# A change to a kernel

A Trainium2 kernel in raw Bass. Each change is traced through the code before it is run; then its result is given, and at the end why.

## The inputs

From the reference program:

~~~python
kernel_name = 'mk_cond_seq_d4_seqx_r8_0c1cfa'
~~~

The reference program's inputs, by name, type and shape:

~~~text
x: float32 [2, 512, 128]
cond_1024: float32 [2, 128]
fside_1x1xSxS_0: float32 [1, 1, 512, 512]
L0_cond_norm_g: float32 [128]
L0_cond_norm_b: float32 [128]
L0_cond_Wq: float32 [128, 128]
L0_cond_bq: float32 [128]
L0_cond_Wk: float32 [128, 128]
L0_cond_bk: float32 [128]
L0_cond_Wv: float32 [128, 128]
L0_cond_bv: float32 [128]
L0_cond_emb_W: float32 [128, 256]
L0_cond_emb_b: float32 [256]
L0_cond_sn_g: float32 [128]
L0_cond_sn_b: float32 [128]
L0_cond_out_W: float32 [128, 128]
L0_cond_out_b: float32 [128]
L1_cond_ada_w: float32 [128, 768]
L1_cond_ada_b: float32 [768]
L1_cond_ssm_w1: float32 [128, 128]
L1_cond_ssm_b1: float32 [128]
L1_cond_ssm_w2: float32 [128, 128]
L1_cond_ssm_b2: float32 [128]
L1_cond_ff_w1: float32 [128, 256]
L1_cond_ff_b1: float32 [256]
L1_cond_ff_w2: float32 [256, 128]
L1_cond_ff_b2: float32 [128]
L2_cond_norm1_g: float32 [128]
L2_cond_norm1_b: float32 [128]
L2_cond_Wq: float32 [128, 128]
L2_cond_Wk: float32 [128, 128]
L2_cond_Wv: float32 [128, 128]
L2_cond_Wo: float32 [128, 128]
L2_cond_norm2_g: float32 [128]
L2_cond_norm2_b: float32 [128]
L2_cond_W1: float32 [128, 512]
L2_cond_W2: float32 [512, 128]
L2_cond_ada_W: float32 [128, 768]
L2_cond_ada_b: float32 [768]
L3_cond_qkv_w: float32 [384, 128]
L3_cond_q_bias: float32 [128]
L3_cond_v_bias: float32 [128]
L3_cond_scale_mul: float32 [1, 16, 1, 1]
L3_cond_proj_w: float32 [128, 128]
L3_cond_proj_b: float32 [128]
L3_cond_fc1_w: float32 [512, 128]
L3_cond_fc1_b: float32 [512]
L3_cond_fc2_w: float32 [128, 512]
L3_cond_fc2_b: float32 [128]
L3_cond_ada_w: float32 [768, 128]
L3_cond_ada_b: float32 [768]
~~~

## The kernel

This version passes the check below. Parts that the changes do not touch are left out, as marked.

~~~python
from contextlib import ExitStack
import numpy as np
import concourse.bass as bass
from concourse import mybir
ALU = mybir.AluOpType
ACT = mybir.ActivationFunctionType
AX = mybir.AxisListType
F32 = mybir.dt.float32
F32R = mybir.dt.float32r
P = 128
B, T, H, DH = 2, 512, 16, 8
TT = T // P
HG = 4
NG = B * H // HG
NE = NG * HG * TT
GB = H // HG
SP = 32
ROLES = 4
SHIFT_ROLE = 3
RING = 3
LN_SCALE, ROOT_LN_SCALE = 2.0 ** 16, 2.0 ** 8
WARM = (8, 0, 4)
NPROB = 16
BOUND, BIAS_RANGE = 60.0, 80.0
BANKS = 3
LAG = 26
LN_EPS = [1e-5, 1e-5, 1e-6, 1e-6, 1e-5, 1e-5, 1e-6, 1e-6]
NLN = len(LN_EPS)
LN_STATE = [0, None, 1, 2, 3, 4, 5, 6]
SHIFTED = (0, 4, 6)
NMOD = 20
NUP = 7
NO_BIAS = (3, 4)
W_LOADS = [
    [("ones", 128), ("center", 128), ("cond", 2), ("scales", 16), ("vec", 100)],
    [("mod0", 256), ("ident", 128), ("blocks", 128), ("l0_q", 128),
     ("l0_k", 128), ("l0_v", 128), ("l0_bq", 128), ("l0_bv", 128), ("l0_o", 128)],
    [("mod", 18 * 128), ("l1_a", 128), ("l1_b", 128), ("l1_c", 256), ("l1_d", 256)],
    [("cos", 512), ("sin", 512), ("qcos", 512), ("qsin", 512), ("l2_q", 128), ("l2_qr", 128), ("l2_k", 128),
     ("l2_kr", 128), ("l2_v", 128), ("l2_o", 512), ("sumsel", HG), ("sumwide", 128), ("l2_a", 512), ("l2_b", 512)],
    [("l3_q", 128), ("l3_k", 128), ("l3_v", 128), ("l3_bv", 128), ("l3_o", 512), ("l3_a", 512), ("l3_b", 512)],
]
NHID = 11
VEC = {}
_at = 0
for _name, _n in [("modb", NMOD), ("g", 2 * NLN), ("b", 2 * NLN), ("outb", 2 * NUP), ("eps", NLN), ("bk", 1),
                  ("hidden", NHID), ("l3_bq", 1), ("scale", 1)]:
    VEC[_name] = _at
    _at += _n
NVEC = 100
MLPS = [
    (2, 1, "l1_a", "l1_b", 0, ACT.Gelu, 1),
    (3, 2, "l1_c", "l1_d", 1, ACT.Gelu_apprx_tanh, 2),
    (5, 4, "l2_a", "l2_b", 3, ACT.Gelu, 4),
    (7, 4, "l3_a", "l3_b", 7, ACT.Gelu_apprx_tanh, 6),
]
MLPS_BLOCKS = {m[2]: m[1] for m in MLPS}
def build(nc, xT, loads, bias_q, bias_k, rows_q, rows_k, out):
    ctx = ExitStack()
    with ctx:
        def sb(name, shape, dt=F32):
            return ctx.enter_context(nc.sbuf_tensor(name, shape, dt))
        def sem(name):
            return ctx.enter_context(nc.semaphore(name))
        wt, load_of = {}, {}
        tiles = []
        for n, cols in enumerate(W_LOADS):
            tile = sb(f"weights{n}", [P, sum(c for _, c in cols)])
            tiles.append(tile)
            at = 0
            for name, c in cols:
                wt[name] = tile[:, at:at + c]
                load_of[name] = n
                at += c
        vec = wt["vec"]
        ones, center_w, ident, blocks, sumsel = wt["ones"], wt["center"], wt["ident"], wt["blocks"], wt["sumsel"]
        state = [sb(f"state{k}", [P, B, T]) for k in range(2)]
        state_b = sb("state_b", [P, B, T])
        xc = sb("xc", [P, B, T])
        sq = sb("sq", [P, B, T])
        lnv = sb("lnv", [P, B, T])
        rstd = sb("rstd", [P, B, T])
        xn = sb("xn", [P, B, T])
        xm = sb("xm", [P, B, T])
        hid = sb("hid", [P, 4, B, T])
        silc = sb("silc", [P, 2])
        mods = sb("mods", [P, NMOD, B])
        scale1 = sb("scale1", [P, NLN - 1, B])
        ln_a = sb("ln_a", [P, NLN, B])
        ln_t = sb("ln_t", [P, NLN - 1, B])
        ln_b = sb("ln_b", [P, NLN, B])
        hid_b = sb("hid_b", [P, NHID, B])
        gate = sb("gate", [P, NUP, B])
        gate_b = sb("gate_b", [P, NUP, B])
        qs = sb("qs", [P, B, T])
        qd = hid[:, 0]
        qe = hid[:, 1]
        qp = hid[:, 2]
        qmx = sb("qmx", [P, B, TT * H])
        qsum = sb("qsum", [P, B, TT * H])
        kmx = sb("kmx", [P, B, 4])
        ke = hid[:, 3]
        ktok = lnv
        vtok = sq
        qT = rstd
        ysb = qs
        silh = xc
        qh = [hid[:, t].bitcast(F32R) for t in range(2)]
        ql = [hid[:, 2 + t].bitcast(F32R) for t in range(2)]
        vx = sb("vx", [P, NG, TT, HG, SP])
        qg = [sb(f"qg{u}", [P, T], F32R) for u in range(RING)]
        kg = [sb(f"kg{u}", [P, HG, T], F32R) for u in range(RING)]
        diag = sb("diag", [P, T])
        mx = [sb(f"mx{u}", [P, TT * HG]) for u in range(2)]
        nmx = [sb(f"nmx{u}", [P, TT, 2, HG], F32R) for u in range(2)]
        mrow = [sb(f"mrow{u}", [HG * 2, T], F32R) for u in range(2)]
        prob = [sb(f"prob{n}", [P, 2, T]) for n in range(NPROB // 2)]
        osb = [sb(f"osb{u}", [P, T]) for u in range(2)]
        inv = [sb(f"inv{u}", [P, TT * HG]) for u in range(2)]
        onorm = hid[:, :, :, :].rearrange("p a b t -> p (a b) t")
        junk = [sb(f"junk{n}", [P, T]) for n in range(2)]
        ctxm = junk[0][:, 0:B * P].rearrange("p (b n) -> p b n", b=B)
        bq_sb = wt["mod"][:, 0:TT * T].rearrange("p (q n) -> p q n", q=TT)
        bk_all = sb("bias_k", [P, TT, T])
        bk_sb = [bk_all[:, t, :] for t in range(TT)]
        qmul = sb("qmul", [P, 3])
        warm = sb("warm", [P, T], mybir.dt.bfloat16)
        flag = sb("flag", [1, 1], mybir.dt.int32)
        smax = sb("smax", [1, 3])
        bmax = sb("bmax", [P, TT])
        bmin = sb("bmin", [P, TT])
        brange = sb("brange", [P, TT])
        over = sb("over", [P, 1])
        over_all = sb("over_all", [P, 1])
        scratch = {(a, t): nc.dram_tensor(f"split_{t}{a}", [NG * HG * DH, ROLES, T], F32).ap()
                   for a in range(2) for t in "qk"}
        ps = ctx.enter_context(nc.psum_tensor("ps", [P, 8, T], F32))
        ld_x = [sem(f"ld_x{b}") for b in range(B)]
        ld_w = [sem(f"ld_w{n}") for n in range(len(W_LOADS))]
        ld_bq, ld_bk = sem("ld_bias_q"), sem("ld_bias_k")
        s_silc, s_modmm, s_mod, s_modok = sem("silu_cond"), sem("mod_products"), sem("mod_steps"), sem("mods_ready")
        s_x, s_xb = sem("x_ready"), sem("x_plus_bias")
        s_xc, s_sq, s_var, s_lnv, s_rstd, s_xnn, s_ln = (
            sem(n) for n in ("ln_centered", "ln_square", "ln_var", "ln_log", "ln_rstd", "ln_scaled", "ln_out"))
        s_hbmm, s_hb = sem("hidden_bias_products"), sem("hidden_bias")
        s_m1, s_hid, s_m2 = sem("mlp_first"), sem("mlp_hidden"), sem("mlp_second")
        s_q0, s_k0, s_v0 = sem("l0_q"), sem("l0_k"), sem("l0_v")
        s_qstep, s_qd, s_qe, s_qp = sem("l0_q_steps"), sem("l0_q_shifted"), sem("l0_q_exp"), sem("l0_q_probs")
        s_kstep, s_kb, s_ke = sem("l0_k_steps"), sem("l0_k_shift"), sem("l0_k_exp")
        s_vtok, s_ktT, s_ktok, s_ctx, s_ctxm, s_qTp, s_qT, s_y, s_ysb, s_silh, s_o0 = (
            sem(n) for n in ("l0_v_ready", "l0_k_turned", "l0_k_tokens", "l0_ctx", "l0_ctx_ready", "l0_q_turned",
                             "l0_q_features", "l0_y", "l0_y_ready", "l0_silu", "l0_out"))
        s_rows = sem("rows_written")
        s_warm = sem("warm_zeros")
        s_ones, s_qmul = sem("ones_rows"), sem("scale_clipped")
        att = []
        for a in range(3):
            att.append({n: sem(f"{n}{a}") for n in (
                "stage0", "stage1", "stage2", "b_raw", "b_exp", "pv", "o_copied", "o_spread",
                "o_norm") + (("bias_exp", "dv_biased", "gp_biased", "o_sum", "o_inv") if a == 2 else
                             ("mrow_in0", "mrow_in1", "a_score", "a_max", "nm_hi", "nm_lo", "m_turned", "m_row", "o_log", "o_rec"))})
            if a == 1:
                att[a]["b_score"] = sem("b_score1")
            if a < 2:
                att[a] |= {n: sem(f"{n}{a}") for n in (
                    "qkv", "rot", "qsum", "hi", "lo", "split_w0", "split_w1", "split_w2", "v_mm", "v_ready", "proj", "t1", "t2", "qf",
                    "nrm", "q_scale", "ln")}
        BOUNDED = 2
        s_flag0, s_over, s_flag, s_bmax, s_bshift, s_bdiag, s_bspread, s_bks = (
            sem(n) for n in ("flag_steps", "over_bounds_summed", "flag", "bias_max", "bias_shifted", "bias_diag",
                             "bias_shift_spread", "bias_k_shifted"))
        s_out = sem("out_written")
        def w(name, a=0, n=P):
            return wt[name][:, a:a + n]
        def prob_of(e):
            return prob[e % NPROB // 2][:, e % 2, :]
        def out_bank(v, i):
            return 6 + i % 2 if v == BOUNDED else 6
        def turn_bank(v, i):
            return 6 + i % 2 if v == BOUNDED else 7
        def v1(name, k=0):
            return vec[:, VEC[name] + k:VEC[name] + k + 1]
        def x_ready(eng, k, b):
            if k == 0:
                eng.wait_ge(ld_x[b], 16)
            else:
                eng.wait_ge(s_x, 2 * (k - 1) + b + 1)
        def loaded(eng, name):
            eng.wait_ge(ld_w[load_of[name]], 16)
        def nth(n, b):
            return 2 * n + b + 1
        def by_bound(eng, program):
            eng.wait_ge(s_flag, 1)
            unbounded = eng.value_load(flag[0:1, 0:1], min_val=0, max_val=1)
            with eng.If(unbounded == 0):
                program(BOUNDED)
            with eng.Else():
                program(1)
        mlp_base, at = [], 0
        for m in MLPS:
            mlp_base.append(at)
            at += 2 * m[1]
        up_of_mlp = {m[6]: n for n, m in enumerate(MLPS)}
        block = ctx.enter_context(nc.Block())
        @block.sync
        def _(sp):
            sp.dma_start(state[0][:, 0, :], xT[:, 0, :]).then_inc(ld_x[0], 16)
            sp.dma_start(tiles[0][:], loads[0]).then_inc(ld_w[0], 16)
            sp.dma_start(state[0][:, 1, :], xT[:, 1, :]).then_inc(ld_x[1], 16)
            for n in range(1, len(W_LOADS)):
                sp.dma_start(tiles[n][:], loads[n]).then_inc(ld_w[n], 16)
            sp.dma_start(bk_all[:], bias_k).then_inc(ld_bk, 16)
            sp.wait_ge(s_modmm, 1)
            sp.dma_start(bq_sb, bias_q).then_inc(ld_bq, 16)
            for a in range(2):
                for t, rows in (("q", rows_q), ("k", rows_k)):
                    sp.dma_start(scratch[a, t][:, SHIFT_ROLE, :], rows).then_inc(s_rows, 16)
            for a in range(2):
                s = att[a]
                def send(piece):
                    b, rows = ((0, slice(0, SP)), (0, slice(SP, P)), (1, slice(0, P)))[piece]
                    count = rows.stop - rows.start
                    done = att[a][f"split_w{piece}"]
                    for t in range(2):
                        dst = scratch[a, "qk"[t]][b * P + rows.start:b * P + rows.stop]
                        sp.wait_ge(att[a]["hi"], 2 * b + t + 1)
                        sp.dma_start((dst[:, 0:2, :], dst[:, 0:3:2, :])[t],
                                     qh[t][rows, b, :].bitcast(F32).unsqueeze(1).to_broadcast([count, 2, T])).then_inc(done, 16)
                        sp.wait_ge(att[a]["lo"], 2 * b + t + 1)
                        sp.dma_start(dst[:, 2 - t, :], ql[t][rows, b, :].bitcast(F32)).then_inc(done, 16)
                def groups(v):
                    s = att[v]
                    def stage(i):
                        if i >= RING:
                            sp.wait_ge(s["b_raw"], 16 * (i - RING + 1))
                        if i in (0, 1, GB):
                            sp.wait_ge(att[a][f"split_w{(0, 1, GB).index(i)}"], 16 * 4)
                        done = s[f"stage{i % RING}"]
                        sp.dma_start(qg[i % RING][:].bitcast(F32),
                                     scratch[a, "q"][i * SP:(i + 1) * SP].rearrange("d r n -> (d r) n")).then_inc(done, 16)
                        for j in range(HG):
                            rows = slice(SP * j, SP * (j + 1))
                            sp.dma_start(kg[i % RING][rows, j, :].bitcast(F32), scratch[a, "k"][(i * HG + j) * DH:(i * HG + j + 1) * DH].rearrange("d r n -> (d r) n")
                                         ).then_inc(done, 16)
                    def stage_m(i):
                        sp.wait_ge(s["m_row"], i + 1)
                        for t in range(2):
                            sp.dma_start(qg[i % RING][SHIFT_ROLE + ROLES * t::SP, :].bitcast(F32),
                                         mrow[i % 2][t * HG:(t + 1) * HG, :].bitcast(F32)).then_inc(s[f"mrow_in{i % 2}"], 16)
# ... lines 250 to 272 left out
        def _(pe):
            mm = nc.tensor.matmul
            def keep_warm(count, bank):
                for _ in range(count):
                    mm(ps[:, bank, :], warm[:, 0:P], warm[:], start=True, stop=True)
            def center(n, b):
                if LN_STATE[n] is None:
                    pe.wait_ge(s_ysb, b + 1)
                    src = ysb
                else:
                    x_ready(pe, LN_STATE[n], b)
                    src = state[LN_STATE[n] % 2]
                mm(ps[:, b, :], center_w, src[:, b, :], start=True, stop=True).then_inc(s_xc, 1)
            def variance(n, b):
                pe.wait_ge(s_sq, nth(n, b))
                mm(ps[:, 2 + b, :], ones, sq[:, b, :], start=True, stop=True).then_inc(s_var, 1)
            def norm(n):
                for b in range(B):
                    center(n, b)
                for b in range(B):
                    variance(n, b)
            def mlp_first(m, b, j):
                n, nb, w1 = MLPS[m][0:3]
                c = b * nb + j
                if j == 0:
                    pe.wait_ge(s_ln, nth(n, b))
                if c >= 4:
                    pe.wait_ge(s_hid, mlp_base[m] + c - 3)
                mm(ps[:, 4 + c % 4, :], w(w1, j * P), xm[:, b, :], start=True, stop=True).then_inc(s_m1, 1)
            def mlp_second(m):
                _, nb, _, w2, _, _, _ = MLPS[m]
                def term(b, j):
                    pe.wait_ge(s_hid, mlp_base[m] + b * nb + j + 1)
                    return mm(ps[:, b, :], w(w2, j * P), hid[:, j, b, :], start=(j == 0), stop=(j == nb - 1))
                return term
            def branch_and_norm(terms, term, done, n, following=None):
                for j in range(terms):
                    last = term(0, j)
                last.then_inc(done, 1)
                for j in range(terms):
                    if j == 1 and n is not None:
                        center(n, 0)
                    if j == 2 and n is not None:
                        variance(n, 0)
                    last = term(1, j)
                last.then_inc(done, 1)
                if n is None:
                    return
                if terms == 1:
                    center(n, 0)
                if terms == 2:
                    variance(n, 0)
                center(n, 1)
                if terms == 1:
                    variance(n, 0)
                if following is not None:
                    mlp_first(following, 0, 0)
                variance(n, 1)
            def mlp(m, n, begun=0, following=None):
                nb = MLPS[m][1]
                for c in range(begun, 2 * nb):
                    mlp_first(m, c // nb, c % nb)
                branch_and_norm(nb, mlp_second(m), s_m2, n, following)
            def attention(a):
                s = att[a]
                def softmax(v):
                    s = att[v]
                    ring = 2 * BANKS if v == BOUNDED else BANKS
                    def a_block(n):
                        i, qt, j = n // 16, n % 16 // 4, n % 4
                        if n % 16 == 0:
                            pe.wait_ge(s[f"stage{i % RING}"], (1 + HG) * 16 * (i // RING + 1))
                        if n >= BANKS:
                            pe.wait_ge(s["a_max"], n - BANKS + 1)
                        mm(ps[:, BANKS + n % BANKS, :], qg[i % RING][:, qt * P:(qt + 1) * P], kg[i % RING][:, j, :],
                           start=True, stop=True).then_inc(s["a_score"], 1)
                    def turn_max(i):
                        pe.wait_ge(s["nm_lo"], i + 1)
                        if i >= 1:
                            pe.wait_ge(s["m_row"], i)
                        if i >= 3:
                            pe.wait_ge(s["o_log"], i - 2)
                        for qt in range(TT):
                            last = nc.tensor.transpose(ps[0:2 * HG, 7, qt * P:(qt + 1) * P],
                                                       nmx[i % 2][:, qt, :, :].rearrange("p t j -> p (t j)").bitcast(F32),
                                                       ident)
                        last.then_inc(s["m_turned"], 1)
                    def score(e):
                        i, kt, j = e // 16, e % 16 // 4, e % 4
                        if e % 16 == 0:
                            if v == BOUNDED:
                                pe.wait_ge(s[f"stage{i % RING}"], (1 + HG) * 16 * (i // RING + 1))
                            else:
                                pe.wait_ge(s[f"mrow_in{i % 2}"], 32 * (i // 2 + 1))
                        if e >= ring:
                            pe.wait_ge(s["b_exp"], e - ring + 1)
                        mm(ps[:, e % ring, :], kg[i % RING][:, j, kt * P:(kt + 1) * P], qg[i % RING][:],
                           start=True, stop=True).then_inc(s["b_raw"], 1)
                    def values(n):
                        i, kt = n // TT, n % TT
                        if v == BOUNDED:
                            pe.wait_ge(s["dv_biased"], 3 * (n + 1))
                            pe.wait_ge(s["gp_biased"], n + 1)
                        else:
                            pe.wait_ge(s["b_exp"], 4 * n + 4)
                        if kt == 0:
                            pe.wait_ge(att[a]["v_ready"], TT * (1 + i // GB))
                            if v == BOUNDED and i >= 2:
                                pe.wait_ge(s["o_norm"], i - 1)
                            if v != BOUNDED and i >= 1:
                                pe.wait_ge(s["o_copied"], i)
                        for j in range(HG):
                            last = mm(ps[SP * j:SP * (j + 1), out_bank(v, i), :], vx[:, i, kt, j, :], prob_of(4 * n + j),
                                      start=(kt == 0), stop=(kt == TT - 1))
                        last.then_inc(s["pv"], 1)
                    def turn_sums(i):
                        pe.wait_ge(s["o_copied"], i + 1)
                        for qt in range(TT):
                            last = mm(ps[:, turn_bank(v, i), qt * HG:(qt + 1) * HG], osb[i % 2][:, qt * P:(qt + 1) * P], sumsel,
                                      start=True, stop=True)
                        last.then_inc(s["o_sum"], 1)
                    def spread_sums(i):
                        pe.wait_ge(s["o_copied"], i + 1)
                        if i >= 1:
                            pe.wait_ge(s["o_log"], i)
                        pe.wait_ge(s["m_row"], min(i + 3, NG))
                        mm(ps[:, 7, :], wt["sumwide"], osb[i % 2][:], start=True, stop=True).then_inc(s["o_spread"], 1)
                    def spread(i):
                        pe.wait_ge(s["o_inv"], i + 1)
                        for qt in range(TT):
                            for j in range(HG):
                                wide = inv[i % 2][:, qt * HG + j:qt * HG + j + 1].to_broadcast([P, SP])
                                last = mm(ps[SP * j:SP * (j + 1), turn_bank(v, i), qt * P:(qt + 1) * P], wide, ident, start=True, stop=True)
                        last.then_inc(s["o_spread"], 1)
                    pe.wait_ge(att[a]["rot"], (8, 2)[a])
                    pe.wait_ge(att[a]["qf"], 4)
                    pe.wait_ge(att[a]["v_ready"], B * TT)
                    if v != BOUNDED:
                        for n in range(LAG):
                            if n == 20:
                                turn_max(0)
                            a_block(n)
                    back = 13 if v == BOUNDED else ring + 3
                    for e in range(NE + back - 2):
                        i = e // 16
                        if e < NE:
                            score(e)
                        if v != BOUNDED and e + LAG < NE:
                            a_block(e + LAG)
                        if e >= back and (e - back) % 4 == 0:
                            values((e - back) // 4)
                        if v != BOUNDED and e % 16 == 9 and i + 1 < NG:
                            turn_max(i + 1)
                        if v == 0 and e == NE - 8:
                            pe.wait_ge(s_bdiag, TT)
                            mm(ps[:, BANKS, :], ones, diag[:], start=True, stop=True).then_inc(s_bspread, 1)
                            pe.wait_ge(s_flag0, 3)
                            mm(ps[:, BANKS + 1, 0:1], ones, over_all[:], start=True, stop=True).then_inc(s_over, 1)
                        if v != BOUNDED and e % 16 == 13 and 1 <= i < NG:
                            spread_sums(i - 1)
                        if v == BOUNDED and e % 16 == 3 and 2 <= i:
                            turn_sums(i - 2)
                        if v == BOUNDED and e % 16 == 7 and 2 <= i:
                            spread(i - 2)
                    keep_warm(WARM[2], 5)
                    if v == BOUNDED:
                        turn_sums(NG - 1)
                        spread(NG - 1)
                    else:
                        spread_sums(NG - 1)
                    def project(b, g):
                        pe.wait_ge(s["o_norm"], b * GB + g + 1)
                        return mm(ps[:, b, :], w(("l2_o", "l3_o")[a], g * P), onorm[:, b * GB + g, :],
                                  start=(g == 0), stop=(g == GB - 1))
                    branch_and_norm(GB, project, att[a]["proj"], (5, 7)[a], following=(2, 3)[a])
                if a == 0:
                    for b in range(B):
                        pe.wait_ge(s_ln, nth(4, b))
                        if b == 0:
                            loaded(pe, "l2_q")
                        for n, name in enumerate(("l2_q", "l2_qr", "l2_k", "l2_kr")):
                            if b:
                                pe.wait_ge(s["rot"], n + 1)
                            mm(ps[:, 4 + n, :], w(name), xm[:, b, :], start=True, stop=True).then_inc(s["qkv"], 1)
                        for t in range(TT):
                            last = mm(ps[:, b, t * P:(t + 1) * P], xm[:, b, t * P:(t + 1) * P], w("l2_v"),
                                      start=True, stop=True)
                        last.then_inc(s["v_mm"], 1)
                else:
                    for b in range(B):
                        pe.wait_ge(s_ln, nth(6, b))
                        for n, name in enumerate(("l3_q", "l3_k")):
                            mm(ps[:, 4 + 2 * b + n, :], w(name), xm[:, b, :], start=True, stop=True).then_inc(s["qkv"], 1)
                        for t in range(TT):
                            last = mm(ps[:, b, t * P:(t + 1) * P], xm[:, b, t * P:(t + 1) * P], w("l3_v"),
                                      start=True, stop=True)
                        last.then_inc(s["v_mm"], 1)
                        for n in range(2 * b, 2 * b + 2):
                            pe.wait_ge(s["t1"], n + 1)
                            if n >= 2:
                                pe.wait_ge(s["t2"], n - 1)
                            mm(ps[:, 2 + n % 2, :], blocks, (xc, sq)[n % 2][:, n // 2, :],
                               start=True, stop=True).then_inc(s["qsum"], 1)
                if a == 0:
                    softmax(0)
                else:
                    by_bound(pe, softmax)
            pe.wait_ge(s_warm, 1)
            keep_warm(WARM[0], 7)
            loaded(pe, "ones")
            pe.wait_ge(s_silc, 1)
            norm(0)
            loaded(pe, "l0_q")
            for b in range(B):
                pe.wait_ge(s_ln, nth(0, b))
                for t in range(TT):
                    last = mm(ps[:, 4 + b, t * P:(t + 1) * P], xm[:, b, t * P:(t + 1) * P], w("l0_q"), start=True, stop=True)
                last.then_inc(s_q0, 1)
                for t in range(TT):
                    last = mm(ps[:, b, t * P:(t + 1) * P], xm[:, b, t * P:(t + 1) * P], w("l0_v"), start=True, stop=True)
                last.then_inc(s_v0, 1)
                mm(ps[:, 2 + b, :], w("l0_k"), xm[:, b, :], start=True, stop=True).then_inc(s_k0, 1)
            for j in range(NMOD):
                if j == 2:
                    loaded(pe, "mod")
                wj = w("mod0", j * P) if j < 2 else w("mod", (j - 2) * P)
                last = mm(ps[:, 7, 2 * j:2 * j + 2], wj, silc[:], start=True, stop=True)
            last.then_inc(s_modmm, 1)
            pe.wait_ge(s_mod, 1)
            for b in range(B):
                pe.wait_ge(s_ke, b + 1)
                for t in range(TT):
                    last = nc.tensor.transpose(ps[:, 6 + b, t * P:(t + 1) * P], ke[:, b, t * P:(t + 1) * P], ident)
                last.then_inc(s_ktT, 1)
            for b in range(B):
                pe.wait_ge(s_ktok, b + 1)
                pe.wait_ge(s_vtok, b + 1)
                for t in range(TT):
                    last = mm(ps[:, b, 0:P], ktok[:, b, t * P:(t + 1) * P], vtok[:, b, t * P:(t + 1) * P],
                              start=(t == 0), stop=(t == TT - 1))
                last.then_inc(s_ctx, 1)
            for b in range(B):
                pe.wait_ge(s_qp, b + 1)
                for t in range(TT):
                    last = nc.tensor.transpose(ps[:, 4 + b, t * P:(t + 1) * P], qp[:, b, t * P:(t + 1) * P], ident)
                last.then_inc(s_qTp, 1)
            for b in range(B):
                pe.wait_ge(s_qT, b + 1)
                pe.wait_ge(s_ctxm, b + 1)
                mm(ps[:, 2 + b, :], ctxm[:, b, :], qT[:, b, :], start=True, stop=True).then_inc(s_y, 1)
            norm(1)
            pe.wait_ge(s_modok, 6)
            for n, _, w1, _, first, _, _ in MLPS:
                loaded(pe, w1)
                for j in range(MLPS_BLOCKS[w1]):
                    c = first + j
                    last = mm(ps[:, 7, 2 * c:2 * c + 2], w(w1, j * P), ln_b[:, n, :], start=True, stop=True)
            last.then_inc(s_hbmm, 1)
            def l0_out(b, _):
                pe.wait_ge(s_silh, b + 1)
                return mm(ps[:, b, :], w("l0_o"), silh[:, b, :], start=True, stop=True)
            keep_warm(WARM[1], 2)
            branch_and_norm(1, l0_out, s_o0, 2)
            mlp(0, 3)
            mlp(1, 4)
            attention(0)
            mlp(2, 6, begun=1)
            loaded(pe, "l3_q")
            attention(1)
            mlp(3, None, begun=1)
        @block.vector
        def _(dv):
            V = nc.vector
            V.memset(warm[:], 0.0).then_inc(s_warm, 1)
            def norm(n, b):
                dv.wait_ge(s_rstd, nth(n, b))
                dv.wait_ge(s_xc, nth(n, b))
                if n in SHIFTED:
                    V.scalar_tensor_tensor(out=xn[:, b, :], in0=ps[:, b, :], scalar=ln_a[:, n, b:b + 1],
                                           in1=rstd[:, b, :], op0=ALU.mult, op1=ALU.mult).then_inc(s_xnn, 1)
                    dv.wait_ge(s_xnn, nth(SHIFTED.index(n), b))
                    V.tensor_scalar(xm[:, b, :], xn[:, b, :], ln_b[:, n, b:b + 1], None, ALU.add).then_inc(s_ln, 1)
                else:
                    V.scalar_tensor_tensor(out=xm[:, b, :], in0=ps[:, b, :], scalar=ln_a[:, n, b:b + 1],
                                           in1=rstd[:, b, :], op0=ALU.mult, op1=ALU.mult).then_inc(s_ln, 1)
            def update(k, b, ready, base):
                dv.wait_ge(ready, base + b + 1)
                if k in NO_BIAS:
                    x_ready(dv, k, b)
                    src = state[k % 2]
                else:
                    dv.wait_ge(s_xb, [0, 1, 2, None, None, 3, 4][k] * 2 + b + 1)
                    src = state_b
                V.scalar_tensor_tensor(out=state[(k + 1) % 2][:, b, :], in0=ps[:, b, :], scalar=gate[:, k, b:b + 1],
                                       in1=src[:, b, :], op0=ALU.mult, op1=ALU.add).then_inc(s_x, 1)
            def update_and_norm(k, ready, base, n):
                for b in range(B):
                    update(k, b, ready, base)
                for b in range(B):
                    if n is not None:
                        norm(n, b)
            def split_pair(s, b, t, src, ready, count):
                dv.wait_ge(ready, count)
                dv.wait_ge(s["hi"], 2 * b + t + 1)
                V.tensor_tensor(ql[t][:, b, :], src, qh[t][:, b, :].bitcast(F32), ALU.subtract).then_inc(s["lo"], 1)
            def attention(a):
                s = att[a]
                if a == 0:
                    for b in range(B):
                        for t in range(2):
                            dst = xn[:, b, :] if t == 0 else junk[b][:]
                            for n in range(2 * t, 2 * t + 2):
                                name, turned = (("qcos", xc), ("qsin", sq), ("cos", lnv), ("sin", rstd))[n]
                                dv.wait_ge(s["qkv"], 4 * b + n + 1)
                                V.tensor_tensor(turned[:, b, :], ps[:, 4 + n, :], wt[name], ALU.mult).then_inc(s["rot"], 1)
                            dv.wait_ge(s["rot"], 4 * b + 2 * t + 2)
                            x1, x2 = ((xc, sq), (lnv, rstd))[t]
                            V.tensor_tensor(dst, x1[:, b, :], x2[:, b, :], ALU.add).then_inc(s["qf"], 1)
                        for t in range(2):
                            split_pair(s, b, t, xn[:, b, :] if t == 0 else junk[b][:], s["qf"], 2 * b + t + 1)
                else:
                    def values(b):
                        dv.wait_ge(s["v_mm"], b + 1)
                        if b == 0:
                            dv.wait_ge(att[0]["pv"], NE // HG)
                        for t in range(TT):
                            V.tensor_tensor(vx[:, b * GB:(b + 1) * GB, t, :, 0:DH],
                                            ps[:, b, t * P:(t + 1) * P].rearrange("p (g j d) -> p g j d", g=GB, j=HG),
                                            wt["l3_bv"].rearrange("p (g j d) -> p g j d", g=GB, j=HG),
                                            ALU.add).then_inc(s["v_ready"], 1)
                    for b in range(B):
                        for t in range(2):
                            dv.wait_ge(s["qsum"], 2 * b + t + 1)
                            V.tensor_scalar((lnv, rstd)[t][:, b, :], ps[:, 2 + t, :], 1e-24, None,
                                            ALU.max).then_inc(s["t2"], 1)
                        if b == 0:
                            dv.wait_ge(s["q_scale"], 1)
                            V.tensor_scalar(qmul[:, 2:3], qmul[:, 1:2], ROOT_LN_SCALE, None, ALU.mult).then_inc(s["q_scale"], 1)
                            dv.wait_ge(s["q_scale"], 2)
                        for t in range(2):
                            n = 2 * b + t
                            dv.wait_ge(s["nrm"], n + 1)
                            if t == 0:
                                dv.wait_ge(s["rot"], b + 1)
                            src = xn[:, b, :] if t == 0 else ps[:, 5 + 2 * b, :]
                            V.scalar_tensor_tensor(out=(xn, qs)[t][:, b, :], in0=src,
                                                   scalar=(qmul[:, 2:3], ROOT_LN_SCALE)[t], in1=(lnv, rstd)[t][:, b, :],
                                                   op0=ALU.mult, op1=ALU.mult).then_inc(s["qf"], 1)
                        for t in range(2):
                            split_pair(s, b, t, (xn, qs)[t][:, b, :], s["qf"], 2 * b + t + 1)
                        values(b)
                def softmax(v):
                    s = att[v]
                    def maximum(n):
                        i, c = n // 16, n % 16
                        dv.wait_ge(s["a_score"], n + 1)
                        dst = mx[i % 2][:, c:c + 1]
                        bank = ps[:, BANKS + n % BANKS, :]
                        if v == 0:
                            V.tensor_reduce(dst, bank, AX.X, ALU.max).then_inc(s["a_max"], 1)
                        else:
                            if n >= 2:
                                dv.wait_ge(s["a_max"], n - 1)
                            V.tensor_tensor_reduce(junk[n % 2][:], bank, bq_sb[:, c // 4, :], 1.0, -3e38,
                                                   ALU.add, ALU.max, dst).then_inc(s["a_max"], 1)
                        if c == 15:
                            dv.wait_ge(s["a_max"], n + 1)
                            if i >= 2:
                                dv.wait_ge(s["m_turned"], i - 1)
                            m = mx[i % 2][:].rearrange("p (q j) -> p q j", q=TT)
                            V.tensor_scalar(nmx[i % 2][:, :, 0, :], m, -1.0, None, ALU.mult).then_inc(s["nm_hi"], 1)
                            dv.wait_ge(s["nm_hi"], i + 1)
                            V.scalar_tensor_tensor(out=nmx[i % 2][:, :, 1, :], in0=m, scalar=-1.0,
                                                   in1=nmx[i % 2][:, :, 0, :].bitcast(F32), op0=ALU.mult,
                                                   op1=ALU.subtract).then_inc(s["nm_lo"], 1)
                    def invert(i):
                        dv.wait_ge(s["o_sum"], i + 1)
                        if i >= 2:
                            dv.wait_ge(s["o_spread"], i - 1)
                        V.reciprocal(inv[i % 2][:], ps[:, turn_bank(v, i), 0:TT * HG]).then_inc(s["o_inv"], 1)
                    def normalise(i):
                        if v == BOUNDED:
                            dv.wait_ge(s["o_spread"], i + 1)
                            by = ps[:, turn_bank(v, i), :]
                        else:
                            dv.wait_ge(s["o_rec"], i + 1)
                            by = rstd[:, i % 2, :]
                        V.tensor_tensor(onorm[:, i, :], osb[i % 2][:], by, ALU.mult).then_inc(s["o_norm"], 1)
                    def add_bias(e):
                        bank = ps[:, e % BANKS, :]
                        dv.wait_ge(s["b_raw"], e + 1)
                        V.tensor_tensor(bank, bank, bk_sb[e % 16 // 4], ALU.add).then_inc(s["b_score"], 1)
                    if v != BOUNDED:
                        for n in range(NE):
                            maximum(n)
                            if v == 1 and n >= LAG:
                                add_bias(n - LAG)
                            if n % 16 == 8 and n // 16 >= 3:
                                normalise(n // 16 - 3)
                        for e in range(NE - LAG, NE):
                            if v == 1:
                                add_bias(e)
                            if e == NE - 12:
                                if v == 0:
                                    bias_maxima()
                                    bias_range()
                                normalise(NG - 3)
                        if v == 0:
                            bias_shift()
                        normalise(NG - 2)
                        normalise(NG - 1)
                    else:
                        for n in range(NE // HG):
                            i, kt = n // TT, n % TT
                            if n == 0:
                                dv.wait_ge(s["bias_exp"], TT)
                            dv.wait_ge(s["b_exp"], 4 * n + 2)
                            pair = prob[4 * n % NPROB // 2]
                            V.tensor_tensor(pair[:], pair[:], bk_sb[kt].unsqueeze(1).to_broadcast([P, 2, T]),
                                            ALU.mult).then_inc(s["dv_biased"], 2)
                            dv.wait_ge(s["b_exp"], 4 * n + 4)
                            V.tensor_tensor(prob_of(4 * n + 2), prob_of(4 * n + 2), bk_sb[kt],
                                            ALU.mult).then_inc(s["dv_biased"], 1)
                            if kt == 3 and i >= 1:
                                invert(i - 1)
                            if kt == 0 and i >= 2:
                                normalise(i - 2)
                        normalise(NG - 2)
                        invert(NG - 1)
                        normalise(NG - 1)
                if a == 0:
                    softmax(0)
                else:
                    by_bound(dv, softmax)
            def bias_maxima():
                dv.wait_ge(ld_bq, 16)
                V.tensor_reduce(bmax[:], bq_sb, AX.X, ALU.max).then_inc(s_bmax, 1)
                dv.wait_ge(s_bmax, 1)
                for t in range(TT):
                    V.tensor_scalar(diag[:, t * P:(t + 1) * P], ident, bmax[:, t:t + 1], float(P),
                                    ALU.mult, ALU.mult).then_inc(s_bdiag, 1)
            def bias_range():
                V.tensor_reduce(bmin[:], bq_sb, AX.X, ALU.min).then_inc(s_bmax, 1)
                dv.wait_ge(s_bmax, 2)
                V.tensor_tensor(brange[:], bmax[:], bmin[:], ALU.subtract).then_inc(s_bmax, 1)
                dv.wait_ge(s_bmax, 3)
                V.tensor_reduce(over[:], brange[:], AX.X, ALU.max).then_inc(s_bmax, 1)
                dv.wait_ge(s_bmax, 4)
                V.tensor_scalar(over_all[:], over[:], BIAS_RANGE, None, ALU.is_gt).then_inc(s_flag0, 1)
            def bias_shift():
                for t in range(TT):
                    V.tensor_scalar(bq_sb[:, t, :], bq_sb[:, t, :], bmax[:, t:t + 1], None,
                                    ALU.subtract).then_inc(s_bshift, 1)
                dv.wait_ge(s_bspread, 1)
                dv.wait_ge(ld_bk, 16)
                for t in range(TT):
                    V.tensor_tensor(bk_sb[t], bk_sb[t], ps[:, BANKS, :], ALU.subtract).then_inc(s_bks, 1)
                dv.wait_ge(s_over, 1)
                V.tensor_tensor(smax[:, 2:3], ps[0:1, BANKS + 1, 0:1], smax[:, 1:2], ALU.add).then_inc(s_flag0, 1)
                dv.wait_ge(s_flag0, 4)
                V.tensor_scalar(flag[:], smax[:, 2:3], 0.0, None, ALU.is_gt).then_inc(s_flag, 1)
            dv.wait_ge(ld_w[0], 16)
# ... lines 735 to 822 left out
        def _(act):
            A = nc.scalar.activation
            def log_exp_table():
                nc.scalar.preload_act_table_set("natural_log_exp_and_others")
            def norm(n, terms=1):
                log_exp_table()
                def square(b):
                    act.wait_ge(s_xc, nth(n, b))
                    A(sq[:, b, :], ps[:, b, :], ACT.Square).then_inc(s_sq, 1)
# ... lines 832 to 841 left out
            def mlp(m):
                _, nb, _, _, bias, func, _ = MLPS[m]
                base = mlp_base[m]
                if m == 0:
                    act.wait_ge(s_hb, 1)
                for b in range(B):
                    for j in range(nb):
                        act.wait_ge(s_m1, base + b * nb + j + 1)
                        A(hid[:, j, b, :], ps[:, 4 + (b * nb + j) % 4, :], func,
                          bias=hid_b[:, bias + j, b:b + 1]).then_inc(s_hid, 1)
# ... lines 852 to 886 left out
                    def m_row(i):
                        act.wait_ge(s["m_turned"], i + 1)
                        if i >= 2:
                            act.wait_ge(s[f"mrow_in{i % 2}"], 32 * (i // 2))
                        A(mrow[i % 2][:], ps[0:2 * HG, 7, :], ACT.Copy).then_inc(s["m_row"], 1)
                    def copy_o(i):
                        act.wait_ge(s["pv"], TT * (i + 1))
                        if i >= 2:
                            act.wait_ge(s["o_norm"], i - 1)
                        A(osb[i % 2][:], ps[:, out_bank(v, i), :], ACT.Copy).then_inc(s["o_copied"], 1)
                    def invert(i):
                        act.wait_ge(s["o_spread"], i + 1)
                        A(lnv[:, i % 2, :], ps[:, 7, :], ACT.Ln).then_inc(s["o_log"], 1)
                        act.wait_ge(s["o_log"], i + 1)
                        if i >= 2:
                            act.wait_ge(s["o_norm"], i - 1)
                        A(rstd[:, i % 2, :], lnv[:, i % 2, :], ACT.Exp, scale=-1.0).then_inc(s["o_rec"], 1)
# ... lines 904 to 975 left out
        def _(gp):
            G = nc.gpsimd
# ... lines 978 to 983 left out
            def biased(k):
                for b in range(B):
                    x_ready(gp, k, b)
                    G.tensor_scalar(state_b[:, b, :], state[k % 2][:, b, :], gate_b[:, k, b:b + 1], None,
                                    ALU.add).then_inc(s_xb, 1)
            def attention(a):
                s = att[a]
                def softmax(v):
                    s = att[v]
                    if v == BOUNDED:
                        gp.wait_ge(s["bias_exp"], TT)
                        for n in range(NE // HG):
                            i, kt = n // TT, n % TT
                            gp.wait_ge(s["b_exp"], 4 * n + 4)
                            G.tensor_tensor(prob_of(4 * n + 3), prob_of(4 * n + 3), bk_sb[kt],
                                            ALU.mult).then_inc(s["gp_biased"], 1)
# ... lines 1000 to 1009 left out
def kernel(**inputs):
# ... lines 1011 to 1014 left out
    def strips(w):
        o = np.zeros((GB, HG, SP, P), f)
        o[:, :, :DH] = w.reshape(GB, HG, DH, P)
        return o.reshape(GB, P, P).transpose(1, 0, 2).reshape(P, GB * P)
    def blocked(w):
        return w.reshape(-1, P, w.shape[1]).transpose(1, 0, 2).reshape(P, -1)
# ... lines 1021 to 1025 left out
    cos, sin = np.tile(cos, (H, 1)), np.tile(sin, (H, 1))
# ... lines 1027 to 1039 left out
    def twice(cols):
        return np.stack([c for c in cols for _ in range(B)], 1)
    vec = np.zeros((P, NVEC), f)
    def put(name, cols):
        cols = cols.reshape(P, -1)
        vec[:, VEC[name]:VEC[name] + cols.shape[1]] = cols
# ... lines 1046 to 1050 left out
    put("eps", np.tile(np.array(LN_EPS, f), (P, 1)))
# ... lines 1052 to 1056 left out
    def wide(row):
        return np.tile(row[None], (P, 1))
# ... lines 1059 to 1082 left out
    arrays["rows_k"] = np.tile((np.arange(DH) < 2).astype(f)[None, :, None], (NG * HG, 1, T)).reshape(-1, T)
    nc = bacc.Bacc("TRN2", target_bir_lowering=False, num_devices=1)
    ap = {n: nc.dram_tensor(n, a.shape, F32, kind="ExternalInput").ap() for n, a in arrays.items()}
    out = nc.dram_tensor("outT", [P, B, T], F32, kind="ExternalOutput").ap()
# ... lines 1087 to 1091 left out
~~~

## The check

Each version is built for the chip and then run in the instruction-level simulator with its race detector on. The run must end, and the outputs must be finite and agree with the reference within bounds. A version can fail by a data race, a semaphore race, a deadlock, NaN or inf, wrong values, a read of memory that it has not written, or a refusal by the build. The simulator fills memory that was never written with NaN and refuses most reads of bytes that still belong to an earlier tile. The race detector takes semaphore waits and drains, with what follows from them, as order. Queue order serves between TensorE's matmuls and transposes, except in the row-tile case below; on another engine it does not order a compute instruction's write after an earlier compute instruction's read, whatever the distance. It also counts as data races, when nothing orders them, two engines on one PSUM bank and 32-partition quadrant, reads included; two matmuls from different row tiles of one tiling mode into one bank and quadrant; and two Pool instructions in which different Q7 cores both read or both write the same 16 partitions, the cores being counted from each operand's start partition. A wait on an engine's compute instruction covers its earlier compute instructions. Most reads of SBUF or PSUM bytes last written under another tensor's name are refused, padding included.

## Change 1, to the kernel above

~~~diff
--- before.py
+++ after.py
@@ -19,7 +19,7 @@
 SHIFT_ROLE = 3
 RING = 3
 LN_SCALE, ROOT_LN_SCALE = 2.0 ** 16, 2.0 ** 8
-WARM = (8, 0, 4)
+WARM = (8, 6, 8)
 NPROB = 16
 BOUND, BIAS_RANGE = 60.0, 80.0
 BANKS = 3
~~~

### Trace

1. The diff has one hunk: `WARM = (8, 0, 4)` becomes `(8, 6, 8)`. `WARM[0]` stays 8. `WARM[1]` goes from 0 to 6, in `keep_warm(WARM[1], 2)`, which touches PSUM bank 2. `WARM[2]` goes from 4 to 8, in `keep_warm(WARM[2], 5)`, bank 5. Each added instruction is `mm(ps[:, bank, :], warm[:, 0:P], warm[:], start=True, stop=True)`. No semaphore, shape or allocation changes.

2. Legality and operands. `warm` is bf16 `[P, T]`, zeroed by `V.memset(warm[:], 0.0).then_inc(s_warm, 1)`, and the PE passes `pe.wait_ge(s_warm, 1)` before its first use. The output is 512 fp32 in one bank. The 8 unchanged matmuls into bank 7 have the same form, with K=128, so they use the full array and no separate row tiles arise. Nothing to object to here.

3. `keep_warm(WARM[2], 5)`, unbounded softmax. Who last reads bank 5? `a_block` writes bank `BANKS + n % BANKS`; n=254 gives 3+2=5. Its reader is `maximum(254)`, the 255th `a_max` increment. Before the warm matmuls, `turn_max(15)` waits `nm_lo` 16. The DVE raises that only after `dv.wait_ge(s["a_max"], n + 1)` with n=255, so 256 maxima are done. Scores use banks 0 to 2 there. The bank is free, whether 4 or 8 matmuls follow.

4. The same call in the bounded softmax: ring is 6, so `score(e)` uses bank `e % 6`, and bank 5 last holds e=251. `values(63)` is issued at e=13+252=265, inside the loop of 256+11=267 trips. It waits `dv_biased` 192 and `gp_biased` 64, and the Pool's 64th multiply waits `b_exp` 256. All exponent reads of bank 5 are therefore complete. The next PE write to bank 5 comes from the MLP, in TensorE queue order. Four more writes only take time.

5. `keep_warm(WARM[1], 2)`: with the count at 0 this call issued nothing, so its bank has to be checked from scratch. The PE order around it is `norm(1)`, `pe.wait_ge(s_modok, 6)`, the hidden-bias matmuls into bank 7, the six warm matmuls, then `branch_and_norm(1, l0_out, s_o0, 2)`.

6. What does bank 2 hold there? `norm(1)` runs `center(1, 0)` into bank 0, `center(1, 1)` into bank 1, then `variance(1, 0)` with `mm(ps[:, 2 + b, :], ones, sq[:, b, :], ...).then_inc(s_var, 1)`: bank 2. `variance(1, 1)` goes to bank 3. The earlier `s_y` product in bank 2 is closed, since `center` waits `s_ysb` 1 and then 2. So bank 2 carries the variance of batch 0, to be turned into `lnv` and `rstd`.

7. When is that variance consumed? The ACT `norm` is partly left out after `square`. The semaphores `ln_var`, `ln_log`, `ln_rstd` and the DVE's `dv.wait_ge(s_rstd, nth(n, b))` show that `rstd` derives from the product announced by `s_var`, so its consumer must read bank 2 after `s_var` reaches nth(1, 0)=3.

8. Does a PE wait cover that read before the warm matmuls? `variance(1, 1)` waits `s_sq` 4, which is raised by a Square of bank 1 and precedes any need for the log. Even if ACT handled batch 0 first, nothing printed requires it, and `square` is its own helper. `pe.wait_ge(s_modok, 6)` concerns the modulation coefficients, which depend on `s_modmm`; its increments are in left-out lines, and nothing printed ties them to the second norm's logarithm. The bank 7 matmuls wait only on `ln_b` and the weights.

9. The wait that would cover it is `pe.wait_ge(s_silh, b + 1)` in `l0_out`: `silh` follows the normalised y. That wait stands inside `branch_and_norm`, after the six warm matmuls, so it protects later writes to bank 2 only. The first warm matmul can start as soon as the hidden-bias products are issued, while bank 2 is still being read or not yet read.

10. What follows from an overlap: the Trainium skill's PSUM page states that a TensorE write and a ScalarE or VectorE read on one bank and quadrant collide rather than stall. Were the write to land first, `warm` being zero, the variance would become 0 and the logarithm would see only epsilon, which would give wrong values.

11. Weighing: the bank 5 call closes by `nm_lo` 16 and by `dv_biased`/`gp_biased`. The bank 2 call has an unordered write after a pending variance read. The race detector would meet it before any output comparison. The residual doubt is whether the hidden `s_modok` increments follow that read. The forecast is a data race on PSUM bank 2.

Verdict before the run: it fails with a data race (chance of passing: 6 in 100).

### Result

The version failed with a data race.

~~~text
PsumBankConflict: PSUM bank conflict (core 0): PE WRITE(ps) and the earlier Activation READ(ps) both use PSUM bank 2, partitions 0-31, and nothing orders them: the earlier instruction is Activation instruction #18 and engine PE is only synchronized with Activation instructions through #17.
Prior Instruction I-4485 : ACT Activation wait:S[ln_var]>=3 out=[dt.float32@lnv_set:[[1024, 128], [1, 512]]] in=[dt.float32@ps_set+1024:[[4096, 128], [1, 512]], dt.float32@weights0_set+341:[[374, 128], [1, 1]], 1, 0] func=ActivationFunctionType.Ln  update:S[ln_log]++1
Current Instruction I-470 :  PE Matmult out=[dt.float32@ps_set+1024:[[4096, 128], [1, 512]]] in=[dt.bfloat16@warm_set:[[512, 128], [1, 512]], dt.bfloat16@warm_set:[[512, 128], [1, 128]]] start_tensor_calc=True stop_tensor_calc=True tile_size=(128, 128) tile_position=(0, 0) 
~~~

## Trying a fix

Steps 7 to 9 found this. I-470 is a warm matmul from `keep_warm(WARM[1], 2)`; I-4485, Activation #18, reads bank 2 after `ln_var` 3. Bank 6 suits the filler without stalling: its turned keys were consumed before `pe.wait_ge(s_ktok, b + 1)` passed.

~~~diff
--- before.py
+++ after.py
@@ -532,5 +532,5 @@
                 pe.wait_ge(s_silh, b + 1)
                 return mm(ps[:, b, :], w("l0_o"), silh[:, b, :], start=True, stop=True)
-            keep_warm(WARM[1], 2)
+            keep_warm(WARM[1], 6)
             branch_and_norm(1, l0_out, s_o0, 2)
             mlp(0, 3)
~~~

Bank 6 was last written by the key transposes of batch 0, whose readers must finish before the passed `s_ktok` wait. Its next printed PE write is an MLP product, behind the warm matmuls in TensorE queue order. No count or allocation changes. The bank 5 call stays covered by its earlier waits. The small remaining risk is a left-out reader of bank 6 not covered by `s_ktok`. Chance of passing: 95 in 100.

The patched version passed the check.

The run confirms that moving the six matmuls to bank 6 clears the conflict, with `WARM = (8, 6, 8)` intact; it was not run on a chip. The patch cures the fault: the write no longer touches the bank of the pending variance, no wait is added, and only the bank of the filler changes. That `s_ktok` covers every reader of bank 6 rests partly on the left-out copies, which the run bears out.

## Why change 1 failed

The deciding rule, from the message and the PSUM page, is that a TensorE write and another engine's read of one bank and quadrant need an order between them, whatever the bytes. Before the change, a count of 0 emitted nothing, and the next PE work after the hidden-bias products began behind the `s_silh` wait.

A chip could be harmed too: the page says that a TensorE write and a ScalarE read on one bank and quadrant at once raise an error and spoil the read, and an earlier write would replace the variance with zeros.

The trace in hindsight. The forecast was right. Steps 6 to 9 decided it. Step 7 inferred a reader from left-out lines; the message confirms it as the `ACT.Ln`. The doubt about `s_modok` is settled: that wait does not cover Activation #18.

Step 3 is false in "n=254", "the 255th `a_max` increment", "`turn_max(15)` waits `nm_lo` 16" and "with n=255, so 256 maxima are done", and step 11 repeats "`nm_lo` 16": `NG` = 2 * 16 // 4 = 8 and `NE` = 8 * 4 * 4 = 128, so the last call is `turn_max(7)`, waiting for 8, and `maximum(125)` is bank 5's last reader of 128 maxima. Step 4 is false in "bank 5 last holds e=251", "`values(63)`", "e=13+252=265", "256+11=267 trips", "`dv_biased` 192", "`gp_biased` 64" and "the Pool's 64th multiply waits `b_exp` 256": `values(31)` comes at e=137, within 139 trips, waiting for 96 and 32; the Pool's 32nd multiply waits for `b_exp` 128, and bank 5 last holds e=125. Both closures survive, and the patched version passes with `WARM[2]` at 8.

To carry over. When a repeat count goes from zero to a positive number, treat its matmuls as new writes: name the accesses, reads and writes, that other engines make to the same PSUM bank and quadrant, and find what orders each against them. For an access that must come first, that order has to take effect before the new matmuls; a wait after them does not cover it.
